# A change to a kernel

A Trainium2 kernel in Tile for eight cores. Each change is traced through the code before it is run; then its result is given, and at the end why.

## The inputs

From the reference program:

~~~python
kernel_name = 'mk_sandwich_d1_jaxref_r8_ee4014'
~~~

The reference program's inputs, by name, type and shape, before any split over the cores:

~~~text
L0_attn_x: bfloat16 [16, 256, 128]
L0_attn_Wq: bfloat16 [128, 128]
L0_attn_Wk: bfloat16 [128, 128]
L0_attn_Wv: bfloat16 [128, 128]
L0_ffn_ln1_g: bfloat16 [128]
L0_ffn_ln1_b: bfloat16 [128]
L0_ffn_ln2_g: bfloat16 [128]
L0_ffn_ln2_b: bfloat16 [128]
L0_ffn_mha_wq: bfloat16 [2, 128, 16, 8]
L0_ffn_mha_bq: bfloat16 [2, 16, 8]
L0_ffn_mha_wk: bfloat16 [2, 128, 16, 8]
L0_ffn_mha_bk: bfloat16 [2, 16, 8]
L0_ffn_mha_wv: bfloat16 [2, 128, 16, 8]
L0_ffn_mha_bv: bfloat16 [2, 16, 8]
L0_ffn_mha_wo: bfloat16 [2, 16, 8, 128]
L0_ffn_mha_bo: bfloat16 [2, 128]
L0_ffn_mha_rw: bfloat16 [128, 2]
L0_ffn_mha_rb: bfloat16 [2]
L0_ffn_ffn_rw: bfloat16 [128, 8]
L0_ffn_ffn_rb: bfloat16 [8]
L0_ffn_fw1: bfloat16 [8, 128, 256]
L0_ffn_fw2: bfloat16 [8, 256, 128]
~~~

## The kernel

This version passes the check below.

~~~python
import numpy as np
import ml_dtypes
import concourse.bass as bass
from concourse import mybir
F32 = mybir.dt.float32
BF16 = mybir.dt.bfloat16
U32 = mybir.dt.uint32
ACT = mybir.ActivationFunctionType
ALU = mybir.AluOpType
ALL = ("core_a", "core_b", "hbm")
NB = 2
SHIFT = 60.0
def input_shard_spec():
    return {"L0_attn_x": (ALL, None, None)}
def _consts():
    c = np.zeros((128, 132), np.float32)
    c[:, :128] = np.eye(128)
    p = np.arange(128)
    for j in range(4):
        c[:, 128 + j] = ((p % 32) // 8 == j)
    return c.astype(ml_dtypes.bfloat16)
def kernel(tc, ins, outs):
    nc = tc.nc
    out = outs[0]
    g_ = lambda n: ins["L0_ffn_" + n]
    const_d = nc.inline_tensor(_consts(), name="consts_tab")
    with tc.sbuf_pool(name="cst", bufs=1) as cst, \
         tc.sbuf_pool(name="wk", bufs=2) as wk, \
         tc.sbuf_pool(name="ex", bufs=3) as exq, \
         tc.psum_pool(name="ps", bufs=1) as ps:
        _n = [0]
        def T(pool, shape, dt, tag=None, **kw):
            _n[0] += 1
            if pool is cst:
                return pool.tile(shape, dt, name=f"{tag}_{_n[0]}", tag=tag, **kw)
            return pool.tile(shape, dt, name=f"{tag}_{_n[0]}", tag=tag, **kw)
        def P(shape, dt, tag="m"):
            _n[0] += 1
            return ps.tile(shape, dt, name=f"p{tag}_{_n[0]}", tag=tag, bufs={"m": 1, "c": 1, "s": 3}[tag])
        xs = []
        for b in range(NB):
            x = T(cst, [128, 2, 128], BF16, f"x{b}")
            nc.sync.dma_start(out=x[:], in_=ins["L0_attn_x"][b].rearrange("(p t) d -> p t d", t=2))
            xs.append(x)
        con = T(cst, [128, 132], BF16, "con")
        nc.scalar.dma_start(out=con[:], in_=const_d[:, :])
        ident = con[:, 0:128]
        msk = con[:, 128:132]
        w_a = []
        for n, eng in (("Wq", nc.scalar), ("Wk", nc.sync), ("Wv", nc.scalar)):
            w = T(cst, [128, 128], BF16, n)
            eng.dma_start(out=w[:], in_=ins["L0_attn_" + n][:, :])
            w_a.append(w)
        def load(name, shape, src, eng=nc.gpsimd, dt=BF16):
            t = T(cst, shape, dt, name)
            eng.dma_start(out=t[:], in_=src)
            return t
        col = lambda ap: ap.rearrange("(d o) -> d o", o=1)
        g1 = load("g1", [128, 1], col(g_("ln1_g")))
        b1 = load("b1", [128, 1], col(g_("ln1_b")))
        g2 = load("g2", [128, 1], col(g_("ln2_g")), nc.sync)
        b2 = load("b2", [128, 1], col(g_("ln2_b")), nc.sync)
        mwq = load("mwq", [128, 2, 128], g_("mha_wq").rearrange("m d h k -> d m (h k)"), nc.sync)
        mwk = load("mwk", [128, 2, 128], g_("mha_wk").rearrange("m d h k -> d m (h k)"), nc.sync)
        mwv = load("mwv", [128, 2, 128], g_("mha_wv").rearrange("m d h k -> d m (h k)"), nc.sync)
        mwo = load("mwo", [128, 2, 128], g_("mha_wo").rearrange("m h k d -> (h k) m d"), nc.sync)
        bq = load("bq", [128, 2], g_("mha_bq").rearrange("m h k -> (h k) m"), nc.sync)
        bv = load("bv", [128, 2], g_("mha_bv").rearrange("m h k -> (h k) m"), nc.sync)
        bo = load("bo", [1, 2, 128], g_("mha_bo").rearrange("(o m) d -> o m d", o=1), nc.sync)
        mrw = load("mrw", [128, 2], g_("mha_rw")[:, :], nc.sync)
        mrb = load("mrb", [1, 2], g_("mha_rb").rearrange("(o m) -> o m", o=1), nc.sync)
        frw = load("frw", [128, 8], g_("ffn_rw")[:, :], nc.sync)
        frb = load("frb", [1, 8], g_("ffn_rb").rearrange("(o m) -> o m", o=1), nc.sync)
        fw1 = load("fw1", [128, 8, 256], g_("fw1").rearrange("e d f -> d e f"), nc.sync)
        fw2 = load("fw2", [128, 8, 2, 128], g_("fw2").rearrange("e (c p) d -> p e c d", p=128), nc.sync)
        mhalf = T(cst, [128, 4], F32, "mhalf")
        nc.gpsimd.memset(mhalf[:], -0.5)
        ebase = T(cst, [128, 4], F32, "ebase")
        nc.gpsimd.memset(ebase[:], float(np.e))
        ones = T(cst, [1, 128], F32, "ones")
        nc.gpsimd.memset(ones[:], 1.0)
        vaug = []
        for b in range(NB):
            row = []
            for i in range(3):
                v = T(cst, [128, 2, 16, 9], BF16, f"vaug{b}{i}")
                nc.gpsimd.memset(v[:], 1.0)
                row.append(v)
            vaug.append(row)
        wT = []
        for i, w in enumerate(w_a):
            p = P([128, 128], BF16, "s")
            nc.tensor.transpose(p[:], w[:], ident)
            t = T(cst, [128, 128], BF16, f"wT{i}")
            nc.vector.tensor_copy(t[:], p[:])
            wT.append(t)
        frwf = T(cst, [128, 8], F32, "frwf")
        nc.vector.tensor_copy(frwf[:], frw[:])
        mrwf = T(cst, [128, 2], F32, "mrwf")
        nc.vector.tensor_copy(mrwf[:], mrw[:])
        rbf = T(cst, [1, 10], F32, "rbf")
        nc.vector.tensor_copy(rbf[:, 0:2], mrb[:])
        nc.vector.tensor_copy(rbf[:, 2:10], frb[:])
        def stats(src, tag):
            st = T(wk, [128, 2, 6], F32, tag + "st")
            mv = T(wk, [128, 2, 2], F32, tag + "mv")
            for t in range(2):
                nc.vector.bn_stats(st[:, t, :], src[:, t, :])
                nc.vector.bn_aggr(mv[:, t, :], st[:, t, :])
            return mv
        def rstd(mv, a, c, tag):
            r = T(wk, [128, 2], F32, tag + "r")
            nc.gpsimd.tensor_scalar(r[:], mv[:, :, 1], float(a), float(c), ALU.mult, ALU.add)
            r2 = T(wk, [128, 2], F32, tag + "r2")
            nc.gpsimd.tensor_tensor(r2[:], r[:], mhalf[:, 0:2], ALU.pow)
            return r2
        def norm(dst, src, mv, r, eng=None):
            eng = eng or nc.vector
            for t in range(2):
                eng.tensor_scalar(dst[:, t, :], src[:, t, :], mv[:, t, 0:1], r[:, t:t + 1], ALU.subtract, ALU.mult)
        def transpose2(src, tag, ptag):
            p = P([128, 2, 128], BF16, ptag)
            for t in range(2):
                nc.tensor.transpose(p[:, t, :], src[:, t, :], ident)
            return p
        def bc(ap, shape):
            return ap.to_broadcast(shape)
        def centered(zT, zsum, tag):
            zc = T(wk, [128, 256], BF16, tag + "zc")
            nc.vector.tensor_scalar(zc[:], zT[:], 256.0, zsum[:], ALU.mult, ALU.subtract)
            return zc
        def qk(zT, zc, wq, wkk, bqc, tag, ptag):
            pq = P([128, 256], F32, ptag)
            nc.tensor.matmul(pq[:], wq, zT[:], start=True, stop=True)
            qm = T(wk, [128, 4, 256], BF16, tag + "qm")
            q_b = pq[:].unsqueeze(1).to_broadcast([128, 4, 256])
            m_b = msk.unsqueeze(2).to_broadcast([128, 4, 256])
            if bqc is None:
                nc.vector.tensor_tensor(qm[:], q_b, m_b, ALU.mult)
            else:
                nc.vector.scalar_tensor_tensor(qm[:], q_b, bqc, m_b, ALU.add, ALU.mult)
            pk = P([128, 256], F32, ptag)
            nc.tensor.matmul(pk[:], wkk, zc[:], start=True, stop=True)
            kT = T(wk, [128, 256], BF16, tag + "kT")
            nc.vector.tensor_copy(kT[:], pk[:])
            return qm, kT
        def attention(qm, kT, va, scale):
            ctx = P([128, 2, 16, 9], F32, "c")
            for jp in range(2):
                e = T(exq, [128, 2, 2, 2, 2, 256], BF16, "e")
                for kt in range(2):
                    for gp in range(2):
                        s = P([128, 2, 512], F32, "s")
                        for gi in range(2):
                            g = 2 * gp + gi
                            nc.tensor.matmul(
                                s[:, gi, :],
                                kT[32 * g:32 * g + 32, kt * 128:(kt + 1) * 128],
                                qm[32 * g:32 * g + 32, 2 * jp:2 * jp + 2, :].rearrange("p a b -> p (a b)"),
                                start=True, stop=True)
                        nc.scalar.activation(
                            e[:, kt, gp].rearrange("p a b c -> p (a b c)"),
                            s[:].rearrange("p a b -> p (a b)"),
                            ACT.Exp, bias=-SHIFT, scale=float(scale))
                for gp in range(2):
                    for gi in range(2):
                        for jj in range(2):
                            h = 4 * (2 * gp + gi) + 2 * jp + jj
                            for qt in range(2):
                                for kt in range(2):
                                    nc.tensor.matmul(
                                        ctx[:, qt, h, :],
                                        e[:, kt, gp, gi, jj, qt * 128:(qt + 1) * 128],
                                        va[:, kt, h, :],
                                        start=(kt == 0), stop=(kt == 1))
            return ctx
        def ctx_norm(ctx, tag, dt):
            r = T(wk, [128, 2, 16], F32, tag + "rc")
            nc.vector.reciprocal(r[:], ctx[:, :, :, 8])
            o = T(wk, [128, 2, 128], dt, tag + "o")
            nc.vector.tensor_tensor(
                o[:].rearrange("p t (h k) -> p (t h) k", k=8),
                ctx[:].rearrange("p t h k -> p (t h) k")[:, :, 0:8],
                r[:].rearrange("p t h -> p (t h)").unsqueeze(2).to_broadcast([128, 32, 8]),
                ALU.mult)
            return o
        st = [dict() for _ in range(NB)]
        def prep1(b, ptag):
            S = st[b]
            tag = f"a{b}"
            mv = stats(xs[b], tag)
            r = rstd(mv, 1.0, 1e-5, tag)
            z = T(wk, [128, 2, 128], BF16, "z1")
            norm(z, xs[b], mv, r)
            pz = transpose2(z, tag, ptag)
            zT = T(wk, [128, 256], BF16, "z1T")
            zsum = T(wk, [128, 1], F32, "z1s")
            nc.vector.tensor_scalar(zT[:], pz[:].rearrange("p a b -> p (a b)"), 1.0, None, ALU.mult, ALU.add, accum_out=zsum[:])
            zc = centered(zT, zsum, "z1")
            S["qm"], S["kT"] = qk(zT, zc, wT[0][:], wT[1][:], None, "a1", ptag)
            pv = P([128, 2, 128], F32, ptag)
            for t in range(2):
                nc.tensor.matmul(pv[:, t, :], zT[:, t * 128:(t + 1) * 128], wT[2][:], start=True, stop=True)
            nc.vector.tensor_copy(vaug[b][0][:, :, :, 0:8].rearrange("p t h k -> p (t h) k"), pv[:].rearrange("p t (h k) -> p (t h) k", k=8))
        def attn1(b):
            S = st[b]
            S["ctx"] = attention(S["qm"], S["kT"], vaug[b][0], 1.0 / (256.0 * np.sqrt(128.0)))
        def post1(b, ptag):
            S = st[b]
            o = ctx_norm(S["ctx"], "a1", F32)
            mv = stats(o, "o1")
            r = rstd(mv, 1.0, 1e-5, "o1")
            o2 = T(wk, [128, 2, 128], F32, "o2")
            norm(o2, o, mv, r)
            x1 = T(wk, [128, 2, 128], F32, "x1")
            nc.vector.tensor_tensor(x1[:], o2[:], xs[b][:], ALU.add)
            S["x1"] = x1
            mv = stats(x1, "n1")
            r12 = rstd(mv, 1.0 + 1e-6, 1e-6 * 1e-5, "n1")
            t1 = T(wk, [128, 2, 128], BF16, "t1")
            norm(t1, x1, mv, r12)
            r1 = rstd(mv, 1.0, 1e-5, "y1")
            y = T(wk, [128, 2, 128], F32, "y")
            norm(y, x1, mv, r1, nc.gpsimd)
            S["y"] = y
            pz = transpose2(t1, "n1", ptag)
            nT = T(wk, [128, 256], BF16, "nT")
            ns = T(wk, [128, 1], F32, "ns")
            nc.vector.scalar_tensor_tensor(nT[:], pz[:].rearrange("p a b -> p (a b)"), g1[:], b1[:].to_broadcast([128, 256]), ALU.mult, ALU.add, accum_out=ns[:])
            zc = centered(nT, ns, "n1")
            S["nT"] = nT
            S["m"] = []
            for m in range(2):
                S["m"].append(qk(nT, zc, mwq[:, m, :], mwk[:, m, :], bq[:, m:m + 1], f"m{m}", ptag))
            pv = P([128, 2, 2, 128], F32, ptag)
            for t in range(2):
                nc.tensor.matmul(pv[:, t].rearrange("p a b -> p (a b)"), nT[:, t * 128:(t + 1) * 128], mwv[:].rearrange("p a b -> p (a b)"), start=True, stop=True)
            for m in range(2):
                nc.vector.tensor_copy(vaug[b][1 + m][:, :, :, 0:8], pv[:, :, m, :].rearrange("p t (h k) -> p t h k", k=8))
            nsb = T(wk, [128, 128], F32, "nsb")
            nc.vector.tensor_scalar(nsb[:], ns[:].to_broadcast([128, 128]), 1.0 / 256.0, None, ALU.mult)
            pl = P([128, 2], F32, ptag)
            nc.tensor.matmul(pl[:], nsb[:], mrwf[:], start=True, stop=False)
            nc.tensor.matmul(pl[:], ones[:], rbf[:, 0:2], start=False, stop=True)
            lg = T(wk, [128, 2], F32, "lg")
            nc.vector.tensor_copy(lg[:], pl[:])
            mx = T(wk, [128, 1], F32, "mx")
            nc.vector.tensor_reduce(mx[:], lg[:], mybir.AxisListType.X, ALU.max)
            nc.vector.tensor_scalar(lg[:], lg[:], mx[:], None, ALU.subtract)
            pe = T(wk, [128, 2], F32, "pe")
            nc.gpsimd.tensor_tensor(pe[:], ebase[:, 0:2], lg[:], ALU.pow)
            sm = T(wk, [128, 1], F32, "sm")
            nc.vector.tensor_reduce(sm[:], pe[:], mybir.AxisListType.X, ALU.add)
            rs = T(wk, [128, 1], F32, "rs")
            nc.vector.reciprocal(rs[:], sm[:])
            pm = T(wk, [128, 2], F32, "pm")
            nc.vector.tensor_scalar(pm[:], pe[:], rs[:], None, ALU.mult)
            S["wo"] = []
            for m in range(2):
                w = T(wk, [128, 128], BF16, f"wop{m}")
                nc.gpsimd.tensor_scalar(w[:], mwo[:, m, :], pm[:, m:m + 1], None, ALU.mult)
                S["wo"].append(w)
            pc = P([1, 128], F32, ptag)
            for m in range(2):
                nc.tensor.matmul(pc[:], bv[:, m:m + 1], S["wo"][m][:], start=(m == 0), stop=(m == 1))
            cr = T(wk, [1, 128], F32, "cr")
            nc.vector.scalar_tensor_tensor(cr[:], bo[:, 0, :], pm[0:1, 0:1], pc[:], ALU.mult, ALU.add)
            cr2 = T(wk, [1, 128], F32, "cr2")
            nc.vector.scalar_tensor_tensor(cr2[:], bo[:, 1, :], pm[0:1, 1:2], cr[:], ALU.mult, ALU.add)
            S["cr"] = cr2
        def attn2(b, m, ptag):
            S = st[b]
            qm, kT = S["m"][m]
            ctx = attention(qm, kT, vaug[b][1 + m], 1.0 / (256.0 * np.sqrt(8.0)))
            o = ctx_norm(ctx, f"m{m}", BF16)
            p = transpose2(o, "c", ptag)
            cT = T(wk, [128, 2, 128], BF16, f"cT{m}")
            nc.vector.tensor_copy(cT[:], p[:])
            S[f"cT{m}"] = cT
        def post2(b, ptag):
            S = st[b]
            po = P([128, 2, 128], F32, ptag)
            for t in range(2):
                nc.tensor.matmul(po[:, t, :], S["cT0"][:, t, :], S["wo"][0][:], start=True, stop=False)
                nc.tensor.matmul(po[:, t, :], ones[:], S["cr"][:], start=False, stop=False)
                nc.tensor.matmul(po[:, t, :], S["cT1"][:, t, :], S["wo"][1][:], start=False, stop=True)
            x2 = T(wk, [128, 2, 128], F32, "x2")
            nc.vector.tensor_tensor(x2[:], po[:], S["y"][:], ALU.add)
            S["x2"] = x2
            mv = stats(x2, "n2")
            r = rstd(mv, 1.0, 1e-6, "n2")
            t2 = T(wk, [128, 2, 128], BF16, "t2")
            norm(t2, x2, mv, r)
            pz = transpose2(t2, "n2", ptag)
            nT = T(wk, [128, 256], BF16, "n2T")
            ns = T(wk, [128, 1], F32, "ns2")
            nc.vector.scalar_tensor_tensor(nT[:], pz[:].rearrange("p a b -> p (a b)"), g2[:], b2[:].to_broadcast([128, 256]), ALU.mult, ALU.add, accum_out=ns[:])
            nsb = T(wk, [128, 128], F32, "nsb2")
            nc.vector.tensor_scalar(nsb[:], ns[:].to_broadcast([128, 128]), 1.0 / 256.0, None, ALU.mult)
            pl = P([128, 8], F32, ptag)
            nc.tensor.matmul(pl[:], nsb[:], frwf[:], start=True, stop=False)
            nc.tensor.matmul(pl[:], ones[:], rbf[:, 2:10], start=False, stop=True)
            lg = T(wk, [128, 8], F32, "lg2")
            nc.vector.tensor_copy(lg[:], pl[:])
            m8 = T(wk, [128, 8], F32, "m8")
            nc.vector.max(m8[:], lg[:])
            i8 = T(wk, [128, 8], U32, "i8")
            nc.vector.max_index(i8[:], m8[:], lg[:])
            d = T(wk, [128, 1], F32, "d")
            nc.vector.tensor_tensor(d[:], m8[:, 1:2], m8[:, 0:1], ALU.subtract)
            e2 = T(wk, [128, 1], F32, "e2")
            nc.gpsimd.tensor_tensor(e2[:], ebase[:, 0:1], d[:], ALU.pow)
            p1 = T(wk, [128, 2], F32, "p1")
            nc.vector.tensor_scalar(p1[:, 1:2], e2[:], 1.0, None, ALU.add)
            nc.vector.reciprocal(p1[:, 0:1], p1[:, 1:2])
            nc.vector.tensor_tensor(p1[:, 1:2], p1[:, 0:1], e2[:], ALU.mult)
            ev = [nc.tensor.value_load(i8[0:1, k:k + 1], min_val=0, max_val=7) for k in range(2)]
            acc = x2
            for k in range(2):
                ph = P([128, 2, 256], F32, "s")
                for c in range(2):
                    nc.tensor.matmul(ph[:, c, :], fw1[:, bass.ds(ev[k], 1), c * 128:(c + 1) * 128].rearrange("p a b -> p (a b)"), nT[:], start=True, stop=True)
                h = T(wk, [128, 2, 256], BF16, f"h{k}")
                nc.scalar.activation(h[:].rearrange("p a b -> p (a b)"), ph[:].rearrange("p a b -> p (a b)"), ACT.Gelu)
                pe = P([128, 2, 128], F32, "s")
                for t in range(2):
                    for c in range(2):
                        nc.tensor.matmul(pe[:, t, :], h[:, c, t * 128:(t + 1) * 128], fw2[:, bass.ds(ev[k], 1), c, :].rearrange("p a b -> p (a b)"), start=(c == 0), stop=(c == 1))
                f = T(wk, [128, 2, 128], F32, f"f{k}")
                nc.vector.scalar_tensor_tensor(f[:].rearrange("p a b -> p (a b)"), pe[:].rearrange("p a b -> p (a b)"), p1[:, k:k + 1], acc[:].rearrange("p a b -> p (a b)"), ALU.mult, ALU.add)
                acc = f
            mv = stats(acc, "fo")
            r = rstd(mv, 1.0, 1e-5, "fo")
            ln = T(wk, [128, 2, 128], F32, "lnf")
            norm(ln, acc, mv, r)
            res = T(wk, [128, 256], BF16, f"res{b}")
            nc.vector.tensor_tensor(res[:], ln[:].rearrange("p a b -> p (a b)"), S["x1"][:].rearrange("p a b -> p (a b)"), ALU.add)
            S["res"] = res
        prep1(0, "s")
        attn1(0)
        prep1(1, "s")
        attn1(1)
        post1(0, "m")
        attn2(0, 0, "m")
        post1(1, "m")
        attn2(0, 1, "m")
        attn2(1, 0, "m")
        attn2(1, 1, "m")
        every = [T(cst, [128, 8, 256], BF16, f"every{b}") for b in range(NB)]
        with tc.collective(replica_groups=[list(range(8))], shared_outs=[e[:] for e in every], sems=NB) as cc:
            for b in range(NB):
                post2(b, "m")
                cc.remote_dma_broadcast_einops(every[b][:], st[b]["res"][:], remote_sem=cc.sems[b], repeat="R p f -> S p R f")
            for b in range(NB):
                cc.wait_inc(cc.sems[b], 16, acquire=[every[b][:]])
        for b in range(NB):
            nc.sync.dma_start(out=out.rearrange("(r b) (p t) d -> b p r (t d)", b=NB, t=2)[b], in_=every[b][:])
~~~

## The check

Each version is built for the chip and then run in the instruction-level simulator with its race detector on. The run must end, and the outputs must be finite and agree with the reference within bounds. A version can fail by a data race, a semaphore race, a deadlock, NaN or inf, wrong values, a read of memory that it has not written, or a refusal by the build. The simulator fills memory that was never written with NaN and refuses most reads of bytes that still belong to an earlier tile. Tile gives a tile its slot at its first write; tiles of one tag take their slots in the order in which the code first writes them, while other ready work may be reordered; a deadlock over slots is found when the kernel is built. The race detector takes semaphore waits and drains, with what follows from them, as order. Queue order serves between TensorE's matmuls and transposes, except in the row-tile case below; on another engine it does not order a compute instruction's write after an earlier compute instruction's read, whatever the distance. It also counts as data races, when nothing orders them, two engines on one PSUM bank and 32-partition quadrant, reads included; two matmuls from different row tiles of one tiling mode into one bank and quadrant; and two Pool instructions in which different Q7 cores both read or both write the same 16 partitions, the cores being counted from each operand's start partition. A wait on an engine's compute instruction covers its earlier compute instructions. Most reads of SBUF or PSUM bytes last written under another tensor's name are refused, padding included.

## Change 1, to the kernel above

~~~diff
--- before.py
+++ after.py
@@ -37,114 +37,139 @@
         def P(shape, dt, tag="m"):
             _n[0] += 1
             return ps.tile(shape, dt, name=f"p{tag}_{_n[0]}", tag=tag, bufs={"m": 1, "c": 1, "s": 3}[tag])
-        xs = []
-        for b in range(NB):
-            x = T(cst, [128, 2, 128], BF16, f"x{b}")
-            nc.sync.dma_start(out=x[:], in_=ins["L0_attn_x"][b].rearrange("(p t) d -> p t d", t=2))
-            xs.append(x)
-        con = T(cst, [128, 132], BF16, "con")
-        nc.scalar.dma_start(out=con[:], in_=const_d[:, :])
-        ident = con[:, 0:128]
-        msk = con[:, 128:132]
-        w_a = []
-        for n, eng in (("Wq", nc.scalar), ("Wk", nc.sync), ("Wv", nc.scalar)):
-            w = T(cst, [128, 128], BF16, n)
-            eng.dma_start(out=w[:], in_=ins["L0_attn_" + n][:, :])
-            w_a.append(w)
-        def load(name, shape, src, eng=nc.gpsimd, dt=BF16):
+        def load(name, shape, src, eng=nc.sync, dt=BF16):
             t = T(cst, shape, dt, name)
             eng.dma_start(out=t[:], in_=src)
             return t
+        xv = [ins["L0_attn_x"][b].rearrange("(p t) d -> p t d", t=2) for b in range(NB)]
+        xs = [None, None]
+        xs[0] = load("x0", [128, 2, 128], xv[0])
+        con = load("con", [128, 132], const_d[:, :], nc.scalar)
+        w_a = [None] * 3
+        w_a[0] = load("Wq", [128, 128], ins["L0_attn_Wq"][:, :])
+        w_a[1] = load("Wk", [128, 128], ins["L0_attn_Wk"][:, :], nc.scalar)
+        xs[1] = load("x1_", [128, 2, 128], xv[1])
+        w_a[2] = load("Wv", [128, 128], ins["L0_attn_Wv"][:, :], nc.scalar)
+        ident = con[:, 0:128]
+        msk = con[:, 128:132]
         col = lambda ap: ap.rearrange("(d o) -> d o", o=1)
         g1 = load("g1", [128, 1], col(g_("ln1_g")))
         b1 = load("b1", [128, 1], col(g_("ln1_b")))
-        g2 = load("g2", [128, 1], col(g_("ln2_g")), nc.sync)
-        b2 = load("b2", [128, 1], col(g_("ln2_b")), nc.sync)
-        mwq = load("mwq", [128, 2, 128], g_("mha_wq").rearrange("m d h k -> d m (h k)"), nc.sync)
-        mwk = load("mwk", [128, 2, 128], g_("mha_wk").rearrange("m d h k -> d m (h k)"), nc.sync)
-        mwv = load("mwv", [128, 2, 128], g_("mha_wv").rearrange("m d h k -> d m (h k)"), nc.sync)
-        mwo = load("mwo", [128, 2, 128], g_("mha_wo").rearrange("m h k d -> (h k) m d"), nc.sync)
-        bq = load("bq", [128, 2], g_("mha_bq").rearrange("m h k -> (h k) m"), nc.sync)
-        bv = load("bv", [128, 2], g_("mha_bv").rearrange("m h k -> (h k) m"), nc.sync)
-        bo = load("bo", [1, 2, 128], g_("mha_bo").rearrange("(o m) d -> o m d", o=1), nc.sync)
-        mrw = load("mrw", [128, 2], g_("mha_rw")[:, :], nc.sync)
-        mrb = load("mrb", [1, 2], g_("mha_rb").rearrange("(o m) -> o m", o=1), nc.sync)
-        frw = load("frw", [128, 8], g_("ffn_rw")[:, :], nc.sync)
-        frb = load("frb", [1, 8], g_("ffn_rb").rearrange("(o m) -> o m", o=1), nc.sync)
-        fw1 = load("fw1", [128, 8, 256], g_("fw1").rearrange("e d f -> d e f"), nc.sync)
-        fw2 = load("fw2", [128, 8, 2, 128], g_("fw2").rearrange("e (c p) d -> p e c d", p=128), nc.sync)
+        mwq = load("mwq", [128, 2, 128], g_("mha_wq").rearrange("m d h k -> d m (h k)"))
+        mwk = load("mwk", [128, 2, 128], g_("mha_wk").rearrange("m d h k -> d m (h k)"))
+        bq = load("bq", [128, 2], g_("mha_bq").rearrange("m h k -> (h k) m"))
+        mwv = load("mwv", [128, 2, 128], g_("mha_wv").rearrange("m d h k -> d m (h k)"))
+        mwo = load("mwo", [128, 2, 128], g_("mha_wo").rearrange("m h k d -> (h k) m d"))
+        bv = load("bv", [128, 2], g_("mha_bv").rearrange("m h k -> (h k) m"))
+        bo = load("bo", [1, 2, 128], g_("mha_bo").rearrange("(o m) d -> o m d", o=1))
+        mrw = load("mrw", [128, 2], g_("mha_rw")[:, :])
+        mrb = load("mrb", [1, 2], g_("mha_rb").rearrange("(o m) -> o m", o=1))
+        g2 = load("g2", [128, 1], col(g_("ln2_g")))
+        b2 = load("b2", [128, 1], col(g_("ln2_b")))
+        frw = load("frw", [128, 8], g_("ffn_rw")[:, :])
+        frb = load("frb", [1, 8], g_("ffn_rb").rearrange("(o m) -> o m", o=1))
+        fw1 = load("fw1", [128, 8, 256], g_("fw1").rearrange("e d f -> d e f"))
+        fw2 = load("fw2", [128, 8, 2, 128], g_("fw2").rearrange("e (c p) d -> p e c d", p=128))
         mhalf = T(cst, [128, 4], F32, "mhalf")
         nc.gpsimd.memset(mhalf[:], -0.5)
         ebase = T(cst, [128, 4], F32, "ebase")
-        nc.gpsimd.memset(ebase[:], float(np.e))
         ones = T(cst, [1, 128], F32, "ones")
-        nc.gpsimd.memset(ones[:], 1.0)
-        vaug = []
-        for b in range(NB):
-            row = []
-            for i in range(3):
-                v = T(cst, [128, 2, 16, 9], BF16, f"vaug{b}{i}")
-                nc.gpsimd.memset(v[:], 1.0)
-                row.append(v)
-            vaug.append(row)
+        onec = T(cst, [128, 1], BF16, "onec")
+        rall = T(cst, [128, 6, 2, 16], F32, "rall")
+        identf = T(cst, [128, 128], F32, "identf")
+        vaug = [[T(cst, [128, 2, 16, 9], BF16, f"vaug{b}{i}") for i in range(3)] for b in range(NB)]
         wT = []
-        for i, w in enumerate(w_a):
-            p = P([128, 128], BF16, "s")
-            nc.tensor.transpose(p[:], w[:], ident)
-            t = T(cst, [128, 128], BF16, f"wT{i}")
-            nc.vector.tensor_copy(t[:], p[:])
-            wT.append(t)
-        frwf = T(cst, [128, 8], F32, "frwf")
-        nc.vector.tensor_copy(frwf[:], frw[:])
-        mrwf = T(cst, [128, 2], F32, "mrwf")
-        nc.vector.tensor_copy(mrwf[:], mrw[:])
-        rbf = T(cst, [1, 10], F32, "rbf")
-        nc.vector.tensor_copy(rbf[:, 0:2], mrb[:])
-        nc.vector.tensor_copy(rbf[:, 2:10], frb[:])
+        def setup_wT():
+            for i, w in enumerate(w_a):
+                p = P([128, 128], BF16, "s")
+                nc.tensor.transpose(p[:], w[:], ident)
+                t = T(cst, [128, 128], BF16, f"wT{i}")
+                nc.scalar.copy(t[:], p[:])
+                wT.append(t)
+        def setup_memsets():
+            for b in range(NB):
+                for i in range(3):
+                    nc.gpsimd.memset(vaug[b][i][:, :, :, 8:9], 1.0)
+            nc.gpsimd.memset(ebase[:], float(np.e))
+            nc.gpsimd.memset(ones[:], 1.0)
+            nc.gpsimd.memset(onec[:], 1.0)
+        K = {}
+        def setup_late():
+            nc.gpsimd.tensor_copy(identf[:], ident)
+            K["mrw"] = T(cst, [128, 2], F32, "mrwf")
+            nc.vector.tensor_scalar(K["mrw"][:], mrw[:], 1.0 / 256.0, None, ALU.mult)
+            K["mrb"] = T(cst, [1, 2], F32, "mrbf")
+            nc.vector.tensor_copy(K["mrb"][:], mrb[:])
+            K["frw"] = T(cst, [128, 8], F32, "frwf")
+            g2f = T(cst, [128, 2], F32, "g2f")
+            nc.vector.tensor_copy(g2f[:, 0:1], g2[:])
+            nc.vector.tensor_copy(g2f[:, 1:2], b2[:])
+            nc.vector.tensor_scalar(K["frw"][:], frw[:], g2f[:, 0:1], 1.0 / 256.0, ALU.mult, ALU.mult)
+            pb = P([1, 8], F32, "m")
+            nc.tensor.matmul(pb[:], b2[:], frw[:], start=True, stop=True)
+            K["frb"] = T(cst, [1, 8], F32, "frbf")
+            nc.vector.tensor_tensor(K["frb"][:], pb[:], frb[:], ALU.add)
         def stats(src, tag):
             st = T(wk, [128, 2, 6], F32, tag + "st")
             mv = T(wk, [128, 2, 2], F32, tag + "mv")
             for t in range(2):
                 nc.vector.bn_stats(st[:, t, :], src[:, t, :])
+            for t in range(2):
                 nc.vector.bn_aggr(mv[:, t, :], st[:, t, :])
             return mv
+        def power(src, tag):
+            r2 = T(wk, [128, 2], F32, tag + "r2")
+            nc.gpsimd.tensor_tensor(r2[:], src[:], mhalf[:, 0:2], ALU.pow)
+            return r2
         def rstd(mv, a, c, tag):
             r = T(wk, [128, 2], F32, tag + "r")
             nc.gpsimd.tensor_scalar(r[:], mv[:, :, 1], float(a), float(c), ALU.mult, ALU.add)
-            r2 = T(wk, [128, 2], F32, tag + "r2")
-            nc.gpsimd.tensor_tensor(r2[:], r[:], mhalf[:, 0:2], ALU.pow)
-            return r2
-        def norm(dst, src, mv, r, eng=None):
+            return power(r, tag)
+        def norm(dst, src, mean, r, eng=None):
             eng = eng or nc.vector
             for t in range(2):
-                eng.tensor_scalar(dst[:, t, :], src[:, t, :], mv[:, t, 0:1], r[:, t:t + 1], ALU.subtract, ALU.mult)
+                eng.tensor_scalar(dst[:, t, :], src[:, t, :], mean[:, t, 0:1], r[:, t:t + 1], ALU.subtract, ALU.mult)
         def transpose2(src, tag, ptag):
             p = P([128, 2, 128], BF16, ptag)
             for t in range(2):
                 nc.tensor.transpose(p[:, t, :], src[:, t, :], ident)
             return p
-        def bc(ap, shape):
-            return ap.to_broadcast(shape)
-        def centered(zT, zsum, tag):
-            zc = T(wk, [128, 256], BF16, tag + "zc")
-            nc.vector.tensor_scalar(zc[:], zT[:], 256.0, zsum[:], ALU.mult, ALU.subtract)
-            return zc
-        def qk(zT, zc, wq, wkk, bqc, tag, ptag):
+        def flat(t):
+            return t[:].rearrange("p a b -> p (a b)")
+        def qk(zT, zsb, wq, wkk, bqc, tag, ptag, pool):
             pq = P([128, 256], F32, ptag)
             nc.tensor.matmul(pq[:], wq, zT[:], start=True, stop=True)
-            qm = T(wk, [128, 4, 256], BF16, tag + "qm")
-            q_b = pq[:].unsqueeze(1).to_broadcast([128, 4, 256])
-            m_b = msk.unsqueeze(2).to_broadcast([128, 4, 256])
-            if bqc is None:
-                nc.vector.tensor_tensor(qm[:], q_b, m_b, ALU.mult)
-            else:
-                nc.vector.scalar_tensor_tensor(qm[:], q_b, bqc, m_b, ALU.add, ALU.mult)
-            pk = P([128, 256], F32, ptag)
-            nc.tensor.matmul(pk[:], wkk, zc[:], start=True, stop=True)
+            pk = P([128, 257], F32, ptag)
+            nc.tensor.matmul(pk[:, 0:256], wkk, zT[:], start=True, stop=True)
+            nc.tensor.matmul(pk[:, 256:257], wkk, zsb[:], start=True, stop=True)
+            qm = [T(wk, [128, 2, 256], BF16, f"{tag}qm{jp}") for jp in range(2)]
             kT = T(wk, [128, 256], BF16, tag + "kT")
-            nc.vector.tensor_copy(kT[:], pk[:])
+            kb = T(wk, [128, 1], F32, tag + "kb")
+            def do_k():
+                nc.vector.tensor_copy(kb[:], pk[:, 256:257])
+                nc.vector.tensor_scalar(kT[:], pk[:, 0:256], 256.0, kb[:], ALU.mult, ALU.subtract)
+            if pool:
+                qT = T(wk, [128, 256], BF16, tag + "qT")
+                if bqc is None:
+                    nc.vector.tensor_copy(qT[:], pq[:])
+                else:
+                    nc.vector.tensor_scalar(qT[:], pq[:], bqc, None, ALU.add)
+                do_k()
+            for jp in range(2):
+                m_b = msk[:, 2 * jp:2 * jp + 2].unsqueeze(2).to_broadcast([128, 2, 256])
+                if pool:
+                    nc.gpsimd.tensor_tensor(qm[jp][:], qT[:].unsqueeze(1).to_broadcast([128, 2, 256]), m_b, ALU.mult)
+                else:
+                    q_b = pq[:].unsqueeze(1).to_broadcast([128, 2, 256])
+                    if bqc is None:
+                        nc.vector.tensor_tensor(qm[jp][:], q_b, m_b, ALU.mult)
+                    else:
+                        nc.vector.scalar_tensor_tensor(qm[jp][:], q_b, bqc, m_b, ALU.add, ALU.mult)
+                    if jp == 0:
+                        do_k()
             return qm, kT
-        def attention(qm, kT, va, scale):
+        last = {}
+        def attention(qm, kT, va, scale, hook=None):
             ctx = P([128, 2, 16, 9], F32, "c")
             for jp in range(2):
                 e = T(exq, [128, 2, 2, 2, 2, 256], BF16, "e")
@@ -156,12 +181,14 @@
                             nc.tensor.matmul(
                                 s[:, gi, :],
                                 kT[32 * g:32 * g + 32, kt * 128:(kt + 1) * 128],
-                                qm[32 * g:32 * g + 32, 2 * jp:2 * jp + 2, :].rearrange("p a b -> p (a b)"),
+                                qm[jp][32 * g:32 * g + 32].rearrange("p a b -> p (a b)"),
                                 start=True, stop=True)
-                        nc.scalar.activation(
+                        last["exp"] = nc.scalar.activation(
                             e[:, kt, gp].rearrange("p a b c -> p (a b c)"),
                             s[:].rearrange("p a b -> p (a b)"),
                             ACT.Exp, bias=-SHIFT, scale=float(scale))
+                if hook is not None and jp == 0:
+                    hook()
                 for gp in range(2):
                     for gi in range(2):
                         for jj in range(2):
@@ -174,83 +201,113 @@
                                         va[:, kt, h, :],
                                         start=(kt == 0), stop=(kt == 1))
             return ctx
-        def ctx_norm(ctx, tag, dt):
-            r = T(wk, [128, 2, 16], F32, tag + "rc")
-            nc.vector.reciprocal(r[:], ctx[:, :, :, 8])
+        def ctx_norm(ctx, i, tag, dt):
+            r = rall[:, i]
+            nc.vector.reciprocal(r, ctx[:, :, :, 8])
             o = T(wk, [128, 2, 128], dt, tag + "o")
             nc.vector.tensor_tensor(
                 o[:].rearrange("p t (h k) -> p (t h) k", k=8),
                 ctx[:].rearrange("p t h k -> p (t h) k")[:, :, 0:8],
-                r[:].rearrange("p t h -> p (t h)").unsqueeze(2).to_broadcast([128, 32, 8]),
+                r.rearrange("p t h -> p (t h)").unsqueeze(2).to_broadcast([128, 32, 8]),
                 ALU.mult)
             return o
         st = [dict() for _ in range(NB)]
-        def prep1(b, ptag):
-            S = st[b]
-            tag = f"a{b}"
-            mv = stats(xs[b], tag)
-            r = rstd(mv, 1.0, 1e-5, tag)
+        def prep1a(b):
+            S = st[b]
+            S["mvx"] = stats(xs[b], f"a{b}")
+            S["rx"] = rstd(S["mvx"], 1.0, 1e-5, f"a{b}")
+        def prep1b(b, ptag, pool):
+            S = st[b]
             z = T(wk, [128, 2, 128], BF16, "z1")
-            norm(z, xs[b], mv, r)
-            pz = transpose2(z, tag, ptag)
+            norm(z, xs[b], S["mvx"], S["rx"])
+            pz = transpose2(z, "z1", ptag)
             zT = T(wk, [128, 256], BF16, "z1T")
-            zsum = T(wk, [128, 1], F32, "z1s")
-            nc.vector.tensor_scalar(zT[:], pz[:].rearrange("p a b -> p (a b)"), 1.0, None, ALU.mult, ALU.add, accum_out=zsum[:])
-            zc = centered(zT, zsum, "z1")
-            S["qm"], S["kT"] = qk(zT, zc, wT[0][:], wT[1][:], None, "a1", ptag)
+            zsum = T(wk, [128, 1], BF16, "z1s")
+            nc.vector.tensor_scalar(zT[:], flat(pz), 1.0, None, ALU.mult, ALU.add, accum_out=zsum[:])
+            S["qm"], S["kT"] = qk(zT, zsum, wT[0][:], wT[1][:], None, "a1", ptag, pool)
+            S["zT"] = zT
+        def prep1c(b, ptag):
+            S = st[b]
             pv = P([128, 2, 128], F32, ptag)
             for t in range(2):
-                nc.tensor.matmul(pv[:, t, :], zT[:, t * 128:(t + 1) * 128], wT[2][:], start=True, stop=True)
+                nc.tensor.matmul(pv[:, t, :], S["zT"][:, t * 128:(t + 1) * 128], wT[2][:], start=True, stop=True)
             nc.vector.tensor_copy(vaug[b][0][:, :, :, 0:8].rearrange("p t h k -> p (t h) k"), pv[:].rearrange("p t (h k) -> p (t h) k", k=8))
         def attn1(b):
             S = st[b]
             S["ctx"] = attention(S["qm"], S["kT"], vaug[b][0], 1.0 / (256.0 * np.sqrt(128.0)))
-        def post1(b, ptag):
-            S = st[b]
-            o = ctx_norm(S["ctx"], "a1", F32)
+        E1, E2 = 1e-5, 1e-6
+        def post1(b, ptag, pool0):
+            S = st[b]
+            mvx = S["mvx"]
+            o = ctx_norm(S["ctx"], 3 * b, "a1", F32)
             mv = stats(o, "o1")
-            r = rstd(mv, 1.0, 1e-5, "o1")
-            o2 = T(wk, [128, 2, 128], F32, "o2")
-            norm(o2, o, mv, r)
+            ro = rstd(mv, 1.0, E1, "o1")
+            cv = T(wk, [128, 2], F32, "cv")
+            jk = T(wk, [128, 128], F32, "jk")
+            od = T(wk, [128, 2, 128], F32, "od")
+            for t in range(2):
+                nc.vector.scalar_tensor_tensor(jk[:], xs[b][:, t, :], mvx[:, t, 0:1], o[:, t, :], ALU.subtract, ALU.mult, accum_out=cv[:, t:t + 1])
+            cv2 = T(wk, [128, 2], F32, "cv2")
+            nc.vector.tensor_scalar(cv2[:], cv[:], 2.0 * (1.0 + E2) / 128.0, None, ALU.mult)
+            vo2 = T(wk, [128, 2], F32, "vo2")
+            nc.vector.tensor_scalar(vo2[:], mv[:, :, 1], 1.0 + E2, None, ALU.mult)
+            vx2 = T(wk, [128, 2], F32, "vx2")
+            nc.vector.tensor_scalar(vx2[:], mvx[:, :, 1], 1.0 + E2, E1 * E2, ALU.mult, ALU.add)
+            for t in range(2):
+                nc.vector.tensor_scalar(od[:, t, :], o[:, t, :], mv[:, t, 0:1], None, ALU.subtract)
+            w1 = T(wk, [128, 2], F32, "w1")
+            w2 = T(wk, [128, 2], F32, "w2")
+            nc.vector.tensor_tensor(w1[:], vo2[:], ro[:], ALU.mult)
+            nc.vector.tensor_tensor(w1[:], w1[:], cv2[:], ALU.add)
+            nc.vector.tensor_tensor(w1[:], w1[:], ro[:], ALU.mult)
+            nc.vector.tensor_tensor(w2[:], w1[:], vx2[:], ALU.add)
+            r12 = power(w2, "n1")
             x1 = T(wk, [128, 2, 128], F32, "x1")
-            nc.vector.tensor_tensor(x1[:], o2[:], xs[b][:], ALU.add)
+            for t in range(2):
+                nc.vector.scalar_tensor_tensor(x1[:, t, :], od[:, t, :], ro[:, t:t + 1], xs[b][:, t, :], ALU.mult, ALU.add)
             S["x1"] = x1
-            mv = stats(x1, "n1")
-            r12 = rstd(mv, 1.0 + 1e-6, 1e-6 * 1e-5, "n1")
             t1 = T(wk, [128, 2, 128], BF16, "t1")
-            norm(t1, x1, mv, r12)
-            r1 = rstd(mv, 1.0, 1e-5, "y1")
-            y = T(wk, [128, 2, 128], F32, "y")
-            norm(y, x1, mv, r1, nc.gpsimd)
-            S["y"] = y
+            norm(t1, x1, mvx, r12)
             pz = transpose2(t1, "n1", ptag)
             nT = T(wk, [128, 256], BF16, "nT")
-            ns = T(wk, [128, 1], F32, "ns")
-            nc.vector.scalar_tensor_tensor(nT[:], pz[:].rearrange("p a b -> p (a b)"), g1[:], b1[:].to_broadcast([128, 256]), ALU.mult, ALU.add, accum_out=ns[:])
-            zc = centered(nT, ns, "n1")
+            ns = T(wk, [128, 1], BF16, "ns")
+            nc.vector.scalar_tensor_tensor(nT[:], flat(pz), g1[:], b1[:].to_broadcast([128, 256]), ALU.mult, ALU.add, accum_out=ns[:])
             S["nT"] = nT
-            S["m"] = []
-            for m in range(2):
-                S["m"].append(qk(nT, zc, mwq[:, m, :], mwk[:, m, :], bq[:, m:m + 1], f"m{m}", ptag))
+            S["ns"] = ns
+            S["w2"] = w2
+            S["m"] = [None, None]
+            S["m"][0] = qk(nT, ns, mwq[:, 0, :], mwk[:, 0, :], bq[:, 0:1], "m0", ptag, pool0)
+        def vproj(b, ptag):
+            nT = st[b]["nT"]
             pv = P([128, 2, 2, 128], F32, ptag)
             for t in range(2):
                 nc.tensor.matmul(pv[:, t].rearrange("p a b -> p (a b)"), nT[:, t * 128:(t + 1) * 128], mwv[:].rearrange("p a b -> p (a b)"), start=True, stop=True)
             for m in range(2):
                 nc.vector.tensor_copy(vaug[b][1 + m][:, :, :, 0:8], pv[:, :, m, :].rearrange("p t (h k) -> p t h k", k=8))
-            nsb = T(wk, [128, 128], F32, "nsb")
-            nc.vector.tensor_scalar(nsb[:], ns[:].to_broadcast([128, 128]), 1.0 / 256.0, None, ALU.mult)
+        def post1b(b, ptag):
+            S = st[b]
+            nT, ns, w2 = S["nT"], S["ns"], S["w2"]
+            S["m"][1] = qk(nT, ns, mwq[:, 1, :], mwk[:, 1, :], bq[:, 1:2], "m1", ptag, True)
+            r = T(wk, [128, 2], F32, "y1r")
+            nc.gpsimd.tensor_scalar(r[:], w2[:], 1.0 / (1.0 + E2), E1 - E1 * E2 / (1.0 + E2), ALU.mult, ALU.add)
+            r1 = power(r, "y1")
+            y = T(wk, [128, 2, 128], F32, "y")
+            norm(y, S["x1"], S["mvx"], r1, nc.gpsimd)
+            S["y"] = y
+            nsf = T(wk, [128, 128], F32, "nsf")
+            nc.vector.tensor_copy(nsf[:], ns[:].to_broadcast([128, 128]))
             pl = P([128, 2], F32, ptag)
-            nc.tensor.matmul(pl[:], nsb[:], mrwf[:], start=True, stop=False)
-            nc.tensor.matmul(pl[:], ones[:], rbf[:, 0:2], start=False, stop=True)
+            nc.tensor.matmul(pl[:], nsf[:], K["mrw"][:], start=True, stop=False)
+            nc.tensor.matmul(pl[:], ones[:], K["mrb"][:], start=False, stop=True)
             lg = T(wk, [128, 2], F32, "lg")
             nc.vector.tensor_copy(lg[:], pl[:])
             mx = T(wk, [128, 1], F32, "mx")
-            nc.vector.tensor_reduce(mx[:], lg[:], mybir.AxisListType.X, ALU.max)
+            nc.vector.tensor_tensor(mx[:], lg[:, 0:1], lg[:, 1:2], ALU.max)
             nc.vector.tensor_scalar(lg[:], lg[:], mx[:], None, ALU.subtract)
             pe = T(wk, [128, 2], F32, "pe")
             nc.gpsimd.tensor_tensor(pe[:], ebase[:, 0:2], lg[:], ALU.pow)
             sm = T(wk, [128, 1], F32, "sm")
-            nc.vector.tensor_reduce(sm[:], pe[:], mybir.AxisListType.X, ALU.add)
+            nc.vector.tensor_tensor(sm[:], pe[:, 0:1], pe[:, 1:2], ALU.add)
             rs = T(wk, [128, 1], F32, "rs")
             nc.vector.reciprocal(rs[:], sm[:])
             pm = T(wk, [128, 2], F32, "pm")
@@ -271,86 +328,119 @@
         def attn2(b, m, ptag):
             S = st[b]
             qm, kT = S["m"][m]
-            ctx = attention(qm, kT, vaug[b][1 + m], 1.0 / (256.0 * np.sqrt(8.0)))
-            o = ctx_norm(ctx, f"m{m}", BF16)
+            ctx = attention(qm, kT, vaug[b][1 + m], 1.0 / (256.0 * np.sqrt(8.0)), (lambda: vproj(b, ptag)) if m == 0 else None)
+            o = ctx_norm(ctx, 3 * b + 1 + m, f"m{m}", BF16)
             p = transpose2(o, "c", ptag)
             cT = T(wk, [128, 2, 128], BF16, f"cT{m}")
             nc.vector.tensor_copy(cT[:], p[:])
             S[f"cT{m}"] = cT
-        def post2(b, ptag):
+        def post2a(b, ptag):
             S = st[b]
             po = P([128, 2, 128], F32, ptag)
-            for t in range(2):
-                nc.tensor.matmul(po[:, t, :], S["cT0"][:, t, :], S["wo"][0][:], start=True, stop=False)
+            nc.tensor.matmul(flat(po), identf[:], flat(S["y"]), start=True, stop=False)
+            for t in range(2):
                 nc.tensor.matmul(po[:, t, :], ones[:], S["cr"][:], start=False, stop=False)
-                nc.tensor.matmul(po[:, t, :], S["cT1"][:, t, :], S["wo"][1][:], start=False, stop=True)
+                nc.tensor.matmul(po[:, t, :], S["cT0"][:, t, :], S["wo"][0][:], start=False, stop=False)
+            for t in range(2):
+                nc.tensor.matmul(po[:, t, :], S["cT1"][:, t, :], S["wo"][1][:], start=False, stop=(t == 1))
+            mv = stats(po, "n2")
+            r = rstd(mv, 1.0, 1e-6, "n2")
             x2 = T(wk, [128, 2, 128], F32, "x2")
-            nc.vector.tensor_tensor(x2[:], po[:], S["y"][:], ALU.add)
+            nc.vector.tensor_copy(flat(x2), flat(po))
             S["x2"] = x2
-            mv = stats(x2, "n2")
-            r = rstd(mv, 1.0, 1e-6, "n2")
             t2 = T(wk, [128, 2, 128], BF16, "t2")
             norm(t2, x2, mv, r)
+            pss = P([128, 1], F32, ptag)
+            for t in range(2):
+                nc.tensor.matmul(pss[:], t2[:, t, :], onec[:], start=(t == 0), stop=(t == 1))
+            ss = T(wk, [128, 1], F32, "ss")
+            nc.vector.tensor_copy(ss[:], pss[:])
             pz = transpose2(t2, "n2", ptag)
+            pl = P([1, 8], F32, ptag)
+            nc.tensor.matmul(pl[:], ss[:], K["frw"][:], start=True, stop=True)
             nT = T(wk, [128, 256], BF16, "n2T")
-            ns = T(wk, [128, 1], F32, "ns2")
-            nc.vector.scalar_tensor_tensor(nT[:], pz[:].rearrange("p a b -> p (a b)"), g2[:], b2[:].to_broadcast([128, 256]), ALU.mult, ALU.add, accum_out=ns[:])
-            nsb = T(wk, [128, 128], F32, "nsb2")
-            nc.vector.tensor_scalar(nsb[:], ns[:].to_broadcast([128, 128]), 1.0 / 256.0, None, ALU.mult)
-            pl = P([128, 8], F32, ptag)
-            nc.tensor.matmul(pl[:], nsb[:], frwf[:], start=True, stop=False)
-            nc.tensor.matmul(pl[:], ones[:], rbf[:, 2:10], start=False, stop=True)
-            lg = T(wk, [128, 8], F32, "lg2")
-            nc.vector.tensor_copy(lg[:], pl[:])
-            m8 = T(wk, [128, 8], F32, "m8")
+            nc.vector.tensor_scalar(nT[:], flat(pz), g2[:], b2[:], ALU.mult, ALU.add)
+            S["n2T"] = nT
+            lg = T(wk, [1, 8], F32, "lg2")
+            nc.vector.tensor_tensor(lg[:], pl[:], K["frb"][:], ALU.add)
+            m8 = T(wk, [1, 8], F32, "m8")
             nc.vector.max(m8[:], lg[:])
-            i8 = T(wk, [128, 8], U32, "i8")
+            i8 = T(wk, [1, 8], U32, "i8")
             nc.vector.max_index(i8[:], m8[:], lg[:])
-            d = T(wk, [128, 1], F32, "d")
+            d = T(wk, [1, 1], F32, "d")
             nc.vector.tensor_tensor(d[:], m8[:, 1:2], m8[:, 0:1], ALU.subtract)
-            e2 = T(wk, [128, 1], F32, "e2")
-            nc.gpsimd.tensor_tensor(e2[:], ebase[:, 0:1], d[:], ALU.pow)
-            p1 = T(wk, [128, 2], F32, "p1")
-            nc.vector.tensor_scalar(p1[:, 1:2], e2[:], 1.0, None, ALU.add)
-            nc.vector.reciprocal(p1[:, 0:1], p1[:, 1:2])
+            e2 = T(wk, [1, 1], F32, "e2")
+            nc.gpsimd.tensor_tensor(e2[:], ebase[0:1, 0:1], d[:], ALU.pow)
+            p1 = T(wk, [1, 2], F32, "p1")
+            sm = T(wk, [1, 1], F32, "sm2")
+            nc.vector.tensor_scalar(sm[:], e2[:], 1.0, None, ALU.add)
+            nc.vector.reciprocal(p1[:, 0:1], sm[:])
             nc.vector.tensor_tensor(p1[:, 1:2], p1[:, 0:1], e2[:], ALU.mult)
+            S["p1"] = p1
+            S["i8"] = i8
+        def post2b(b, ptag):
+            S = st[b]
+            i8 = S["i8"]
             ev = [nc.tensor.value_load(i8[0:1, k:k + 1], min_val=0, max_val=7) for k in range(2)]
-            acc = x2
+            dv = [nc.vector.value_load(i8[0:1, k:k + 1], min_val=0, max_val=7) for k in range(2)]
+            pp = P([128, 2], F32, "m")
+            nc.tensor.matmul(pp[:], ones[:], S["p1"][:], start=True, stop=True)
+            pb = T(wk, [128, 2], F32, "pb")
+            nc.vector.tensor_copy(pb[:], pp[:])
+            pf = P([128, 2, 128], F32, "s")
+            nc.tensor.matmul(flat(pf), identf[:], flat(S["x2"]), start=True, stop=False)
+            hs, w2s = [], []
             for k in range(2):
                 ph = P([128, 2, 256], F32, "s")
                 for c in range(2):
-                    nc.tensor.matmul(ph[:, c, :], fw1[:, bass.ds(ev[k], 1), c * 128:(c + 1) * 128].rearrange("p a b -> p (a b)"), nT[:], start=True, stop=True)
+                    nc.tensor.matmul(ph[:, c, :], fw1[:, bass.ds(ev[k], 1), c * 128:(c + 1) * 128].rearrange("p a b -> p (a b)"), S["n2T"][:], start=True, stop=True)
                 h = T(wk, [128, 2, 256], BF16, f"h{k}")
-                nc.scalar.activation(h[:].rearrange("p a b -> p (a b)"), ph[:].rearrange("p a b -> p (a b)"), ACT.Gelu)
-                pe = P([128, 2, 128], F32, "s")
+                gl = nc.scalar.activation(flat(h), flat(ph), ACT.Gelu)
+                tc.add_manual_dep(gl.ins, last["exp"].ins.name, mybir.DependencyInfo(mybir.DependencyClass.NoSync, mybir.DependencyReason.DATA), reason="one table switch")
+                hs.append(h)
+                w = T(wk, [128, 2, 128], BF16, f"fw2s{k}")
+                nc.vector.tensor_scalar(w[:].rearrange("p a b -> p (a b)"), fw2[:, bass.ds(dv[k], 1)].rearrange("p e a b -> p (e a b)"), pb[:, k:k + 1], None, ALU.mult)
+                w2s.append(w)
+            for k in range(2):
                 for t in range(2):
                     for c in range(2):
-                        nc.tensor.matmul(pe[:, t, :], h[:, c, t * 128:(t + 1) * 128], fw2[:, bass.ds(ev[k], 1), c, :].rearrange("p a b -> p (a b)"), start=(c == 0), stop=(c == 1))
-                f = T(wk, [128, 2, 128], F32, f"f{k}")
-                nc.vector.scalar_tensor_tensor(f[:].rearrange("p a b -> p (a b)"), pe[:].rearrange("p a b -> p (a b)"), p1[:, k:k + 1], acc[:].rearrange("p a b -> p (a b)"), ALU.mult, ALU.add)
-                acc = f
-            mv = stats(acc, "fo")
+                        nc.tensor.matmul(pf[:, t, :], hs[k][:, c, t * 128:(t + 1) * 128], w2s[k][:, c, :], start=False, stop=(k == 1 and t == 1 and c == 1))
+            mv = stats(pf, "fo")
             r = rstd(mv, 1.0, 1e-5, "fo")
-            ln = T(wk, [128, 2, 128], F32, "lnf")
-            norm(ln, acc, mv, r)
-            res = T(wk, [128, 256], BF16, f"res{b}")
-            nc.vector.tensor_tensor(res[:], ln[:].rearrange("p a b -> p (a b)"), S["x1"][:].rearrange("p a b -> p (a b)"), ALU.add)
+            fd = T(wk, [128, 2, 128], F32, "fd")
+            for t in range(2):
+                nc.vector.tensor_scalar(fd[:, t, :], pf[:, t, :], mv[:, t, 0:1], None, ALU.subtract)
+            res = T(wk, [128, 2, 128], BF16, f"res{b}")
+            for t in range(2):
+                nc.vector.scalar_tensor_tensor(res[:, t, :], fd[:, t, :], r[:, t:t + 1], S["x1"][:, t, :], ALU.mult, ALU.add)
             S["res"] = res
-        prep1(0, "s")
+        prep1a(0)
+        setup_wT()
+        prep1b(0, "s", False)
+        prep1c(0, "s")
+        setup_memsets()
         attn1(0)
-        prep1(1, "s")
+        prep1a(1)
+        prep1b(1, "m", True)
+        prep1c(1, "m")
         attn1(1)
-        post1(0, "m")
+        post1(0, "m", False)
+        setup_late()
         attn2(0, 0, "m")
-        post1(1, "m")
+        post1b(0, "m")
+        post1(1, "m", True)
         attn2(0, 1, "m")
+        post1b(1, "m")
         attn2(1, 0, "m")
+        post2a(0, "m")
         attn2(1, 1, "m")
         every = [T(cst, [128, 8, 256], BF16, f"every{b}") for b in range(NB)]
         with tc.collective(replica_groups=[list(range(8))], shared_outs=[e[:] for e in every], sems=NB) as cc:
             for b in range(NB):
-                post2(b, "m")
-                cc.remote_dma_broadcast_einops(every[b][:], st[b]["res"][:], remote_sem=cc.sems[b], repeat="R p f -> S p R f")
+                if b:
+                    post2a(b, "m")
+                post2b(b, "m")
+                cc.remote_dma_broadcast_einops(every[b][:], flat(st[b]["res"]), remote_sem=cc.sems[b], repeat="R p f -> S p R f")
             for b in range(NB):
                 cc.wait_inc(cc.sems[b], 16, acquire=[every[b][:]])
         for b in range(NB):
~~~

### Trace

1. The hunks, in order.
 - Loads go through `load` with default `nc.sync`. The order changes, and `x1_` becomes the tag of the second input.
 - New cst tiles are `onec`, `rall`, `identf`, `mrwf`, `mrbf`, `frwf`, `g2f` and `frbf`. The vaug memset shrinks to column 8.
 - `setup_wT` copies on ScalarE. `stats`, `power`, `rstd` and `norm` are reshaped.
 - `qk` takes a bf16 sum, `pk` becomes [128,257], `qm` becomes two tiles, and a Pool branch appears.
 - `attention` gains a hook, and `ctx_norm` writes slices of `rall`.
 - `post1` gets its variance from a covariance; `vproj` and `post1b` are split off.
 - `post2a` and `post2b` use identity matmuls, a one-partition router and scaled `fw2` slices. A manual dependency is added and the main order is new.

2. Loads. Is any constant read without a writer? `con`, `w_a[0..2]` and `xs[0..1]` are each loaded under their own tile before first use. Tag `x1_` in cst is distinct from `x1` in wk. Every cst tag occurs once, so `bufs=1` never recycles.

3. vaug: `memset(vaug[b][i][:, :, :, 8:9], 1.0)` leaves columns 0 to 7 unwritten. For i=0, `prep1c` writes `0:8` before `attn1(b)`. For i=1 and 2, `vproj(b)` writes both. The hook runs at jp=0 of `attn2(b, 0)`, before the ctx matmuls in the code, and `attn2(b, 1)` comes later. `setup_memsets()` precedes `attn1(0)`. All nine columns therefore have a writer.

4. First use of the other constants. `ones`, `onec` and `ebase` are set in `setup_memsets()`, and their readers lie in `post1b` and later. `K` and `identf` come from `setup_late()`, before `post1b(0)` and `post2a(0)`. `pb` is b2 [128,1] by frw [128,8], giving [1,8], which matches `K["frb"]`.

5. PSUM size. `s` takes 2*512*4 = 4096 bytes, two banks, times 3 = 6. `c` is 2*16*9*4 = 1152 bytes, one bank. The largest `m` is `pv` at 2048 bytes, and `pk` is 257*4 = 1028 bytes. The total is 8 banks.

6. `pk` has two `start=True` matmuls in one bank, on columns 0:256 and 256:257. The Trainium skill's PSUM page says the first-matmul flag clears bits and not data, and nothing accumulates afterwards. Both column ranges keep their values.

7. Can one-slot `m` deadlock in `post1(0, "m", False)`? The code's Vector order is qm[0] (reads `pq`), `do_k()` (reads `pk`), then qm[1] (reads `pq`). `pk` cannot be written until `pq` is released, which needs qm[1]. Taken as a fixed queue order this would be a cycle. However, qm[1] depends only on `pq`, `bq`, `msk` and its own tag's slot, so it is ready work and may be placed before `do_k()`. Its tag `m0qm1` does not order it after kb or kT. No cycle remains. In `prep1b(0, "s", False)` three slots hold pz, pq and pk.

8. Remaining `m` order: pv in the hook, the transpose of `attn2(0,0)`, then pq, pk, pl and pc in `post1b(0)`, then pz, pq and pk in `post1(1)`. Each is released by a Vector read that needs no later `m` tile. With the Pool branch, `qT` frees `pq` before `pk`. In `post2a`, po is freed by stats and the x2 copy, pss by ss, pz by nT, and pl last.

9. `c` has one slot: the ctx of `attn2(0,0)` needs the ctx of `attn1(1)` released by `ctx_norm` in `post1(1)`, which is coded later. That norm needs `rall[:, 3]` and the second `a1o` slot, both free, and no `m` tile. It can move ahead. In `post2b`, `pf`, ph0 and ph1 fill exactly three `s` slots; `pf` then needs only h and w2s.

10. wk tags with two bufs: each is allocated at most twice, once per batch. The a0 and a1 statistics have separate names. `jk` is written for t=0 and t=1 within one tile, a tracked write after write. The exq tiles stay in code order at three slots.

11. Accumulation in `po`: the identity matmul with `start=True` covers all 256 columns, so every later add finds its bits set. `pf` is built the same way, and the final stop is at t=1. `ones` is fp32 against fp32 `cr`, while `cT` and `wo` are both bf16, so no single matmul mixes types.

12. Arithmetic of `post1`. Mean(o2) is zero, so mean(x1) = mean(x). Var(x1) = vx + 2·ro·cov + ro²·vo. The code gives ((vo2·ro + cv2)·ro) + vx2, where cv2 is 2(1+E2)/128 times the product sum. That equals (1+E2)var + E1·E2, the earlier argument. For y, w2/(1+E2) + E1 − E1·E2/(1+E2) = var + E1. Both agree.

13. Are bf16 `zsum` and `ns` too coarse? The key shift is common to all keys, and softmax cancels it; only magnitude matters for `SHIFT`. `ns` also feeds the soft two-way router, an error near 2^-9 relative. The hard top-2 router uses `pss`, a fp32 sum of bf16 t2, with g2 folded into `frw` and b2·frw into `frb`. Near ties aside, the choice holds.

14. Does the build accept `accum_out=zsum[:]` with zsum in BF16, where it was F32 before? The Trainium skill does not say that a bf16 accumulator destination is illegal; it only describes the accumulator read as a separate instruction. Whether the builder checks it cannot be read from the lines. This stays open.

15. Scalar operands: `g2[:], b2[:]` share bf16, as the VectorE page requires of two pointer scalars. `kb`, `g2f` and `pb` are fp32 beside fp32 immediates. Pool operands are all SBUF: qT, msk, ebase, x1. PSUM inputs per Vector instruction: `lg` reads pl and SBUF frb, and qm reads pq and SBUF msk. One each.

16. `add_manual_dep(gl.ins, last["exp"].ins.name, ...)`: could it point backward? The edge is stored on the first instruction toward the named one, the same sense as an edge from later work to an earlier instruction. All exps precede the collective, so gelu after the last exp makes no cycle. `dv` is loaded on Vector from `i8[0:1]`, written there by `max_index` at partition 0. `fw2[:, ds(dv,1)]` flattens to 256 columns, matching `w`.

17. Weighing. No race, slot cycle, unwritten read or algebra error was followed to a failure. The riskiest new access is qm[1]'s late read of `pq` in the single `m` slot, closed by its dependence on `pq` and not on `pk`, which leaves it free to move. The main residual is a builder refusal of the bf16 accumulator, ahead of a routing near tie. The forecast is a pass with moderate confidence.

Verdict before the run: it passes the check (chance of passing: 63 in 100).

### Result

The version passed the check.

## Why change 1 passed

A near version read memory that it had not written, or went out of bounds:

~~~text
concourse.bass_interp.WorkerFailure: Worker process crashed during simulation: 1 (exit code 1), 2 (exit code 1), 3 (exit code 1), 4 (exit code 1), 5 (exit code 1), 6 (exit code 1), 7 (exit code 1), 8 (exit code 1)
Worker 1 raised RuntimeError: Attempt to read data for sbuf tensor vaug01_31_160 (id: 36) accessed memory that's partially uninitialized
(The other workers' errors are in this exception's `raised`, and on stderr.)
~~~

From that version to this one:

~~~diff
--- before.py
+++ after.py
@@ -170,5 +170,5 @@
             return qm, kT
         last = {}
-        def attention(qm, kT, va, scale):
+        def attention(qm, kT, va, scale, hook=None):
             ctx = P([128, 2, 16, 9], F32, "c")
             for jp in range(2):
@@ -188,4 +188,6 @@
                             s[:].rearrange("p a b -> p (a b)"),
                             ACT.Exp, bias=-SHIFT, scale=float(scale))
+                if hook is not None and jp == 0:
+                    hook()
                 for gp in range(2):
                     for gi in range(2):
@@ -276,7 +278,6 @@
             S["m"] = [None, None]
             S["m"][0] = qk(nT, ns, mwq[:, 0, :], mwk[:, 0, :], bq[:, 0:1], "m0", ptag, pool0)
-        def post1b(b, ptag):
-            S = st[b]
-            nT, ns, w2 = S["nT"], S["ns"], S["w2"]
+        def vproj(b, ptag):
+            nT = st[b]["nT"]
             pv = P([128, 2, 2, 128], F32, ptag)
             for t in range(2):
@@ -284,4 +285,7 @@
             for m in range(2):
                 nc.vector.tensor_copy(vaug[b][1 + m][:, :, :, 0:8], pv[:, :, m, :].rearrange("p t (h k) -> p t h k", k=8))
+        def post1b(b, ptag):
+            S = st[b]
+            nT, ns, w2 = S["nT"], S["ns"], S["w2"]
             S["m"][1] = qk(nT, ns, mwq[:, 1, :], mwk[:, 1, :], bq[:, 1:2], "m1", ptag, True)
             r = T(wk, [128, 2], F32, "y1r")
@@ -325,5 +329,5 @@
             S = st[b]
             qm, kT = S["m"][m]
-            ctx = attention(qm, kT, vaug[b][1 + m], 1.0 / (256.0 * np.sqrt(8.0)))
+            ctx = attention(qm, kT, vaug[b][1 + m], 1.0 / (256.0 * np.sqrt(8.0)), (lambda: vproj(b, ptag)) if m == 0 else None)
             o = ctx_norm(ctx, 3 * b + 1 + m, f"m{m}", BF16)
             p = transpose2(o, "c", ptag)
~~~

The near version broke at the value projection of the inner attention. `setup_memsets` now fills only `vaug[b][i][:, :, :, 8:9]`, so columns 0 to 7 exist only once a copy writes them. Earlier, the whole tile was memset to 1.0.

In the near version the copies into `vaug[b][1 + m][:, :, :, 0:8]` stood inside `post1b`. The main order runs `attn2(0, 0, "m")` before `post1b(0, "m")`, so the context matmuls of the first call took `va[:, kt, h, :]`, all nine columns, with eight unwritten. The message names `vaug01_31_160`, batch 0 and i=1, "partially uninitialized", which fits: column 8 written, the rest not.

In this version `vproj` holds those copies, and `if hook is not None and jp == 0: hook()` calls it after the score matmuls of jp == 0 and before the first ctx matmul of m == 0. It writes both i=1 and i=2, so `attn2(b, 1, ...)` is served too. `vaug[b][0]` is written by `prep1c(b, ...)` before `attn1(b)`.

The deciding rule comes from the check as stated: most reads of never-written memory are refused, here that of `va[:, kt, h, :]` by the context matmuls. Tile can order a read only after a write that the code places before it.

On a chip. No chip run of this version is shown, and a pass in the simulator leaves that open.

The trace in hindsight. Step 3 decided it: it named the shrunken memset, which the near version shares, and the hook at jp=0 and the copies of `vproj`, the lines in which the near version differs. Some details are false. Step 1 lists `mrwf` and `frwf` as new cst tiles, but the version before already had both; it is `rbf` that was replaced. Step 8 starts the remaining `m` order at the hook's `pv` and leaves out the `pb` of `setup_late()`, which comes before it and is released by the Vector add into `K["frb"]`. Step 14 says that the Trainium skill only describes the accumulator read as a separate instruction, but its page on DVE scalar operands also says that this read rejects int32 tensors at compile time. In step 15, "kb, g2f and pb are fp32 beside fp32 immediates" does not hold for `pb`, whose instruction has `pb[:, k:k + 1], None`. The trace's numbers recount correctly, among them 8 PSUM banks, 1152 bytes for `c`, 2048 for `pv` and 1028 for `pk`.

The result settles, for build and simulator, step 14's doubt over the bf16 `accum_out`, the one-slot `m` order of step 7, where the trace relied on reordering, the late `ctx_norm` of step 9, and the dependency direction guessed in step 16. It also shows that step 13's rounding stays within bounds for this input. The weighing in step 17 named the `pq` read as riskiest; the evidence shows the `vaug` columns instead.

To carry over. When a full memset is cut down to part of a tile and the copies that fill the rest move between functions, follow the call order and check that every remaining column is written before the first matmul that reads the whole tile.
